# Gated attention over samples, then a gated triangle multiplication layer

A Trainium2 kernel in raw Bass, and a series of changes to it. Each change is traced through the code, then its result is given.

The kernel keeps the activations in `xT` with (e d) on the partitions and 4096 token columns, handled in eight steps of 512. In pipelined periods GPSIMD, Vector and Scalar engines normalise a step, TensorE forms scores and attention output with softmax work on the other engines, and the Vector engine adds the projected result from `bank_w` into `xT`. A second phase normalises `xT` per sample into `z1`, projects it to `a_buf` and `b_buf`, multiplies these in four triangle groups, and brings the product into `kT` through DRAM. The last phase multiplies the projected `kT` by a gate, adds `xT` as the residual through `x1_nfb`, transposes and stores. Each engine has its own instruction stream, many buffers are reused under several names, and explicit semaphore counts order the handovers between engines.

## The inputs

The reference program's inputs, by name, type and shape:

~~~text
x: float32 [16, 32, 32, 32]
L0_conv_ln_w: float32 [32]
L0_conv_ln_b: float32 [32]
L0_conv_Wq: float32 [32, 128]
L0_conv_Wk: float32 [32, 128]
L0_conv_Wv: float32 [32, 128]
L0_conv_Wg: float32 [32, 128]
L0_conv_bg: float32 [128]
L0_conv_Wo: float32 [128, 32]
L0_conv_bo: float32 [32]
L1_conv_alpha_in: float32 [1]
L1_conv_beta_in: float32 [1]
L1_conv_W_la: float32 [32, 32]
L1_conv_b_la: float32 [32]
L1_conv_W_ga: float32 [32, 32]
L1_conv_b_ga: float32 [32]
L1_conv_W_lb: float32 [32, 32]
L1_conv_b_lb: float32 [32]
L1_conv_W_gb: float32 [32, 32]
L1_conv_b_gb: float32 [32]
L1_conv_alpha_o: float32 [1]
L1_conv_beta_o: float32 [1]
L1_conv_W_go: float32 [32, 32]
L1_conv_b_go: float32 [32]
L1_conv_W_lo: float32 [32, 32]
L1_conv_b_lo: float32 [32]
~~~

## The kernel

This version passes the check below. Parts that the changes do not touch are left out, as marked.

~~~python
import concourse.bass as bass
from concourse import mybir
from contextlib import ExitStack
f32 = mybir.dt.float32
f16 = mybir.dt.float16
bf16 = mybir.dt.bfloat16
ACT = mybir.ActivationFunctionType
ALU = mybir.AluOpType
AX = mybir.AxisListType
N, L, D, H, C = 16, 32, 32, 8, 16
A2, A4 = 4, 8
SB = 4
NS = L // SB
QS = SB * A4
COLS = QS * N
HP = H // 2
EPS = 1e-5
HI, LO = 0, 1
def build(nc, x, ln_w, ln_b, Wq, Wk, Wv, Wg, bg, Wo, bo, al_in, be_in, W_la, b_la, W_ga, b_ga,
          W_lb, b_lb, W_gb, b_gb, al_o, be_o, W_go, b_go, W_lo, b_lo, out):
    ctx = ExitStack()
    with ctx:
        def sb(name, shape, dt=f32):
            return ctx.enter_context(nc.sbuf_tensor(name, shape, dt))
        sem_names = {}
        def sem(name):
            s = ctx.enter_context(nc.semaphore(name))
            sem_names[name] = s
            return s
# ... lines 30 to 37 left out
        Z = sb("Z", [128, 2, A4, 2, A2, D, SB], f16)
        t_sb = sb("t_sb", [128, 2, QS, H, N], f16)
        S_sb = sb("S_sb", [128, QS, A2, N])
        PP = sb("PP", [128, 2, QS, 128], f16)
        P2 = PP[:, 0].rearrange("p q (k m) -> p q k m", k=2)
        PT = PP[:, 1]
# ... lines 44 to 108 left out
        a_buf = [u_sb[:, 2 * k:2 * k + 2].rearrange("p h q i -> p (h q i)")
                 .rearrange("p (c i) -> p c i", c=D) for k in (0, 1)]
        b_buf = [u_sb[:, 4 + 2 * k:6 + 2 * k].rearrange("p h q i -> p (h q i)")
                 .rearrange("p (c i) -> p c i", c=D) for k in (0, 1)]
        x_perm = u_sb[:, :, :, :].rearrange("p h q i -> p (h q i)").rearrange("p (b e d) -> p b e d", b=L, e=A2)
        bbd = [PP[:, :, :, :].rearrange("p k q m -> p (k q m)").bitcast(f32)
               .rearrange("p (n c j) -> p n c j", n=4, j=L), x_tok[:, :, :, :].rearrange("p a b c -> p (a b c)").rearrange("p (n c j) -> p n c j", n=4, j=L)]
        gt = [S_sb[:, 4 * k:4 * k + 4].rearrange("p q a n -> p (q a n)")
              .rearrange("p (m c a) -> p m (c a)", a=A2, m=2) for k in range(3)]
        x1_nfb = xT[:, :].rearrange("p (b f n) -> p b n f", f=A4, n=N)
        k_sb = og[:, :, :].rearrange("p h c -> p (h c)")
        kT = th[:, :, :, :].rearrange("p k h c -> p (k h c)")
        tg = Z[:, :, :, :, :, :, :].rearrange("p r f k e d b -> p (r f k e d b)").bitcast(f32)
        x2 = tg[:, 4096:8192]
        tg = tg[:, 0:4096]
        pair_n = lambda v, u: v[:, :, 2 * u:2 * u + 2]
        unit4 = lambda v, u: pair_n(v.rearrange("p (b n f) -> p b n f", n=N, f=A4), u)
        unit = lambda v, u: unit4(v, u).rearrange("p b n f -> p b (n f)")
        unit_ps = lambda bank: bank[:, :].rearrange("p (f n b) -> p b n f", f=A4, n=2)
        kT_u = lambda u: kT.rearrange("p (f m) -> p f m", f=A4)[:, :, 64 * u:64 * u + 64]
        z1_u = lambda p, u: z1[p][:, :, 2 * u:2 * u + 2].rearrange("p f n b -> p f (n b)")
        bank_lo = lambda u: PS[(7, 0, 3, 4, 5, 6, 7, 0)[UNITS.index(u)]]
        out_tok = u_sb[:, :, :, :].rearrange("p h q i -> p (h q i)").rearrange("p (a b d) -> p a b d", a=A2, b=L)
        zn_dram = nc.dram_tensor("zn_dram", [N, A4, NS, 2, A2, D * SB], f16, kind="Internal").ap()
        k_dram = nc.dram_tensor("k_dram", [D, A4, A2, N * L], f32, kind="Internal").ap()
        PS = [ctx.enter_context(nc.psum_tensor(f"PS{i}", [128, 512], f32)) for i in range(8)]
# ... lines 135 to 200 left out
        z1_l = [sem("z1_l0"), sem("z1_l1")]
        pj_mm = sem("pj_mm")
        pj_th = sem("pj_th")
        pj_ok = sem("pj_ok")
        bbd_ld = [sem("bbd_ld0"), sem("bbd_ld1")]
        k_mm = sem("k_mm")
        k_cp = sem("k_cp")
        k_sq = sem("k_sq")
        k_st = [sem("k_st0"), sem("k_st1")]
        kT_ld = [sem(f"kT_ld{g}") for g in range(4)]
        go_mm = sem("go_mm")
        go_th = sem("go_th")
        k_ok = sem("k_ok")
        ks_mm = sem("ks_mm")
        lo_mm = sem("lo_mm")
        lo_s = sem("lo_s")
        lo_g = sem("lo_g")
        x2_ok = [sem("x2_ok0"), sem("x2_ok1")]
        x2_mm = sem("x2_mm")
        x2_cp = [sem("x2_cp0"), sem("x2_cp1")]
        out_st = sem("out_st")
        LZ, LV = 7, 4
        LOOPS = (NS - 4) // 2
        UNITS = (0, 2, 4, 1, 3, 5, 6, 7)
        POOL_UNITS = (0, 2, 1, 3)
        NZ_MASKS, NZ_Z = 15, 3
        WTS, WTS2 = 16 * 9, 16 * 16
        def bcast(ap, axis, n):
            v = ap.unsqueeze(axis)
            return v.to_broadcast([n if i == axis else s for i, s in enumerate(v.shape)])
        edb = lambda z: z.rearrange("p e b d -> p e d b")
        def wait_zn(engine, j):
            if j == 0:
                engine.wait_ge(ln_0, LZ)
            else:
                engine.wait_ge(ln_z, LZ * j)
# ... lines 237 to 239 left out
        def sp_store(sp, j, par):
            wait_zn(sp, j)
            sp.dma_start(zn_dram.rearrange("n f s k e m -> (n f) s (k e m)")[:, bass.ds(j, 1)],
                         zn_tok[:, par].rearrange("p k e d b -> p (k e d b)").unsqueeze(1)).then_inc(zn_st[par], 16)
        def sp_period(sp, j, par, half, last=False):
            sp.wait_ge(zT_ok, j + 1)
            if j == 1:
# ... lines 247 to 261 left out
        def k_store(engine, g):
            engine.wait_ge(k_cp, 2 * g + 2)
            src = k_sb.rearrange("p (s c m) -> p s c m", s=2, c=8)[:, g % 2]
            dst = k_dram[:, :, :, 128 * g:128 * g + 128]
            engine.dma_start(dst.rearrange("(c8 c4) f e m -> c4 (f e) c8 m", c4=4)
                             .rearrange("c4 i c8 m -> (c4 i) c8 m"), src).then_inc(k_st[g % 2], 16)
        def k_load(engine, g):
            engine.wait_ge(k_st[g % 2], 16 * (g // 2 + 1))
            for e in range(A2):
                engine.dma_start(kT.rearrange("p (f m) -> p f m", f=A4)[D * e:D * e + D, :, 128 * g:128 * g + 128],
                                 k_dram[:, :, e, 128 * g:128 * g + 128]).then_inc(kT_ld[g], 16)
        @block.sync
        def _(sp):
# ... lines 275 to 305 left out
            sp_period(sp, NS - 1, 1, NS // 2 - 1, last=True)
            def bbd_load(g):
                sp.wait_ge(pj_ok, 16 * (g + 1))
                if g == 0:
                    sp.wait_ge(bbd_z, 2)
                if g >= 2:
                    sp.wait_ge(k_mm, 2 * (g - 1))
                for n in range(4):
                    rows = slice(L * n, L * n + L)
                    sp.dma_start(bbd[g % 2][rows, n].rearrange("p c j -> p (c j)"),
                                 b_buf[g % 2][rows].rearrange("p c j -> p (c j)")).then_inc(bbd_ld[g % 2], 16)
            bbd_load(0)
            bbd_load(1)
            k_store(sp, 0)
            k_load(sp, 0)
            bbd_load(2)
            k_store(sp, 1)
            k_load(sp, 1)
            bbd_load(3)
            k_store(sp, 2)
            k_load(sp, 2)
            k_store(sp, 3)
            k_load(sp, 3)
            for i in range(0, NS, 2):
                for m in (i, i + 1):
                    sp.wait_ge(x2_cp[m % 2], m // 2 + 1)
                sp.dma_start(out_dst[:, :, SB * D * i:SB * D * (i + 2)],
                             out_tok[:, :, SB * i:SB * (i + 2)].rearrange("p e b d -> p e (b d)")).then_inc(out_st, 16)
            sp.wait_ge(out_st, 16 * (NS // 2))
        def pool_ln_front(pool, j, par):
            z = zc[:, par].rearrange("p e b d -> p e (b d)").rearrange("p e (b d) -> p e b d", d=D)
            if j >= 2:
                wait_zn(pool, j - 2)
            nc.gpsimd.tensor_tensor(z, x_tok[:, :, bass.ds(j * SB, SB), :],
                                    bcast(bcast(gn_r[:, :], 1, SB), 1, A2), ALU.mult).then_inc(ln_z, 1)
            pool.wait_ge(ln_z, LZ * (j - 1) + 1)
            zf = zc[:, par].rearrange("p e b d -> p (e b) d")
            nc.gpsimd.tensor_tensor(zf, zf, bcast(gn_sh[:, :], 1, A2 * SB), ALU.add).then_inc(ln_z, 1)
        def pool_ln_back(pool, j, par):
            zf = zc[:, par].rearrange("p e b d -> p (e b) d")
            pool.wait_ge(ln_v, LV * (j + 1))
            nc.gpsimd.tensor_tensor(ln_rs[:, par], ln_ve[:, par], minus_half[:, 0:A2 * SB], ALU.pow).then_inc(ln_z, 1)
            pool.wait_ge(ln_z, LZ * (j - 1) + 3)
            nc.gpsimd.tensor_tensor(zf, zf, bcast(ln_rs[:, par], 2, D), ALU.mult).then_inc(ln_z, 1)
            pool.wait_ge(ln_z, LZ * (j - 1) + 4)
            nc.gpsimd.tensor_tensor(zf, zf, bcast(w_bc[:, :], 1, A2 * SB), ALU.mult).then_inc(ln_z, 1)
            pool.wait_ge(ln_z, LZ * (j - 1) + 5)
            nc.gpsimd.tensor_tensor(zf, zf, bcast(b_bc[:, :], 1, A2 * SB), ALU.add).then_inc(ln_z, 1)
        def pool_ln_low(pool, j, par):
            pool.wait_ge(ln_a, j + 1)
            nc.gpsimd.tensor_tensor(zn_tok[:, par, LO], edb(zc[:, par]), zn_tok[:, par, HI], ALU.subtract).then_inc(ln_z, 1)
        def pool_norm(pool, m, ks):
            pool.wait_ge(p_rec, 2 * m + ks[0] // 2 + 1)
            for k in ks:
                P = S_sb[:, 8 * k:8 * k + 8].rearrange("p q a n -> p (q a) n")
                nc.gpsimd.tensor_tensor(P, P, bcast(rden[:, 32 * k:32 * k + 32], 2, N), ALU.mult).then_inc(p_nrm, 1)
        def p_low(engine, ops, m, ks):
            for k in ks:
                P = S_sb[:, 8 * k:8 * k + 8].rearrange("p q a n -> p q (a n)")
                engine.wait_ge(p_hi, 4 * m + k + 1)
                ops.tensor_tensor(P2[:, 8 * k:8 * k + 8, LO], P, P2[:, 8 * k:8 * k + 8, HI],
                                  ALU.subtract).then_inc(p_lo, 1)
        def pool_sqx(pool, s):
            pool.wait_ge(x1_ok, s + 1)
            v = xT[:, bass.ds(s * COLS, COLS)]
            nc.gpsimd.tensor_tensor(sqx[:, :], v, v, ALU.mult).then_inc(x1_sq, 1)
        def pool_period(pool, j, par, tail=True, LN=True, stats=True):
            if LN and not (j == 0):
                pool_ln_front(pool, j + 1, 1 - par)
            if tail:
                pool_norm(pool, j - 1, (0, 1))
            if stats:
                pool_sqx(pool, j - 3)
            if tail:
                pool_norm(pool, j - 1, (2, 3))
            if LN:
                pool_ln_back(pool, j + 1, 1 - par)
            own = tail and not (j == 1)
            if own:
                p_low(pool, nc.gpsimd, j - 1, (0, 1))
            if LN:
                pool_ln_low(pool, j + 1, 1 - par)
            if own:
                p_low(pool, nc.gpsimd, j - 1, (2, 3))
        def z1_norm(engine, ops, g, done):
            for n in range(4 * g, 4 * g + 4):
                ops.tensor_scalar(z1f[g % 2][:, :, n % 4], xT[:, :].rearrange("p (b f n) -> p f b n", f=A4, n=N)[:, :, :, n],
                                  g2[:, 10, n:n + 1], g2[:, 11, n:n + 1], ALU.mult, ALU.add).then_inc(done, 1)
        def z1_low(engine, ops, g, done):
            halves = 2 if g == 0 else 1
            for k in range(halves):
                fs = slice(A4 // halves * k, A4 // halves * (k + 1))
                engine.wait_ge(z1_h, g + k + 1 + (g > 0))
                ops.tensor_tensor(z1[LO][:, fs, 4 * g:4 * g + 4], z1f[g % 2][:, fs], z1[HI][:, fs, 4 * g:4 * g + 4],
                                  ALU.subtract).then_inc(done, 1)
        def pool_clear2():
            zeros = lambda v: nc.gpsimd.memset(v, 0.0)
            zeros(B1[:, :, :, :, :].rearrange("p k m d e -> p (k m d e)").bitcast(f32))
            zeros(W1_bd[:, :, :, :, :, :].rearrange("p l k m d e -> p (l k m d e)").bitcast(f32))
            zeros(Wgo_bd[:, :, :, :].rearrange("p l e d -> p (l e d)").bitcast(f32))
            zeros(Wlo_bd[:, :, :].rearrange("p e d -> p (e d)"))
            nc.gpsimd.memset(ones_bf[:, :], 1.0)
            nc.gpsimd.memset(ones_col[:, :], 1.0)
            nc.gpsimd.memset(allsum[:, 0], 1.0 / (A2 * N * D))
            nc.gpsimd.memset(allsum[:, 1], 1.0 / (N * L * L * D)).then_inc(zeros_w2, 1)
        @block.gpsimd
        def _(pool):
            nc.gpsimd.memset(minus_half[:, :], -0.5).then_inc(zeros_z, 1)
            seq = seqsum[:, :].rearrange("p (n f) -> p n f", f=A4)
            chn = chsum[:, :].rearrange("p (e c) -> p e c", c=D)
            nc.gpsimd.memset(ident[:, :], 0.0).then_inc(zeros_z, 1)
            nc.gpsimd.memset(seqsum[:, :], 1.0 / (L * L)).then_inc(zeros_z, 1)
            nc.gpsimd.memset(headmask[:, :], 1.0).then_inc(zeros_z, 1)
# ... lines 419 to 431 left out
            for k in range(A2):
                if k:
                    pool.wait_ge(zeros_z, 10 + k)
                nc.gpsimd.affine_select(out=chn, in_=chn, compare_op=ALU.not_equal, fill=1.0 / (L * L), base=-D * k,
                                        pattern=[[0, A2], [-1, D]], channel_multiplier=1).then_inc(zeros_z, 1)
            nc.gpsimd.tensor_copy(ident16[:, :], ident[:, :]).then_inc(zeros_z, 1)
            chunk = lambda e: x_tok[:, e].rearrange("p b d -> p (b d)")
            for k in range(2):
# ... lines 440 to 448 left out
            pool_clear2()
            for j in range(3):
                pool_period(pool, j, j % 2, tail=j >= 1, stats=False)
            for it in range(LOOPS):
                for i in range(2):
                    pool_period(pool, 2 * it + 3 + i, 1 - i)
            for j in range(NS - 1, NS + 2):
                pool_period(pool, j, j % 2, tail=j <= NS, LN=j < NS - 1)
            nc.gpsimd.memset(bbd[1].rearrange("p n c j -> p (n c j)"), 0.0).then_inc(bbd_z, 1)
            pool.wait_ge(u_mm, 8 * NS)
            nc.gpsimd.memset(bbd[0].rearrange("p n c j -> p (n c j)"), 0.0).then_inc(bbd_z, 1)
            pool.wait_ge(g2_ok, 15)
            z1_norm(pool, nc.gpsimd, 1, z1_m[1])
            pool.wait_ge(z1_l[0], 2)
            z1_norm(pool, nc.gpsimd, 2, z1_m[1])
            pool.wait_ge(z1_l[0], 3)
            z1_norm(pool, nc.gpsimd, 3, z1_m[1])
            z1_low(pool, nc.gpsimd, 2, z1_l[1])
            z1_low(pool, nc.gpsimd, 3, z1_l[1])
            pool.wait_ge(k_ok, 4)
            nc.gpsimd.tensor_tensor(col[:, KR:KR + 1], col[:, RV:RV + 1], minus_half[:, 0:1], ALU.pow).then_inc(rsq_k, 1)
            for u in POOL_UNITS:
                pool.wait_ge(lo_g, UNITS.index(u) + 1)
                nc.gpsimd.tensor_tensor(unit4(x2, u), unit4(x2, u), pair_n(x1_nfb, u), ALU.add).then_inc(x2_ok[0], 1)
        def act_ln_square(act, j, par):
            act.wait_ge(ln_v, LV * j + 2)
            nc.scalar.activation(sq[:, 0:512], zc[:, par].rearrange("p e b d -> p (e b d)"),
                                 ACT.Square).then_inc(ln_q, 1)
        def act_ln_high(act, j, par, half):
            if j == 0:
                act.wait_ge(ln_0, 6)
            else:
                act.wait_ge(ln_z, LZ * (j - 1) + 6)
            if j >= 2:
                act.wait_ge(zn_st[par], 16 * half)
            nc.scalar.copy(zn_tok[:, par, HI], edb(zc[:, par])).then_inc(ln_a, 1)
        def act_znT(act, j):
            if j == 1:
                act.wait_ge(zbd_ld, 64)
            act.wait_ge(zT_mm, j + 1)
            src = bank_w[:, :].bitcast(f16).rearrange("p (k n f) -> p k f n", f=A4, n=N)
            dst = znT[:, :, :].rearrange("p k c -> p (k c)").rearrange("p (k f n) -> p k f n", f=A4, n=N)
            nc.scalar.copy(dst, src).then_inc(zT_ok, 1)
        def act_weights(act):
            for r in range(2):
                nc.scalar.copy(Wv_p[:, r::2, r], wv_in[:, r::2]).then_inc(wprep_a, 1)
            act.wait_ge(wT_mm, 4)
            nc.scalar.mul(w12_f[:, 64:128], PS[6][:, 64:128], 0.5)
            nc.scalar.copy(w12_f[:, 0:64], PS[6][:, 0:64])
            nc.scalar.copy(w12_f[:, 128:192], PS[6][:, 128:192]).then_inc(wprep_a, 1)
# ... lines 499 to 501 left out
            def u_copies(ks):
                for k in ks:
                    act.wait_ge(u_mm, 8 * s + k + 1)
                    nc.scalar.copy(u_sb[:, :, 4 * k:4 * k + 4].rearrange("p h q i -> p q h i"),
                                   bank_u(k)[:, :].rearrange("p (q h i) -> p q h i", q=4, h=H)).then_inc(u_ok, 1)
            def p_high(ks):
                for k in ks:
                    act.wait_ge(p_nrm, 4 * m + k + 1)
                    if m >= 1:
                        act.wait_ge(pt_mm, 4 * (m - 1) + k + 1)
                    nc.scalar.copy(P2[:, 8 * k:8 * k + 8, HI],
                                   S_sb[:, 8 * k:8 * k + 8].rearrange("p q a n -> p q (a n)")).then_inc(p_hi, 1)
            def t_high(hs):
                for h in hs:
                    act.wait_ge(t_mm, H * j + h + 1)
                    nc.scalar.copy(t_sb[:, HI, :, h], bank_tg(h)[:, :].rearrange("p (q i) -> p q i", i=N)).then_inc(t_hi, 1)
            def exps(ks):
                for k in ks:
                    act.wait_ge(s_sub, 4 * j + k + 1)
                    v = S_sb[:, 8 * k:8 * k + 8].rearrange("p q a n -> p (q a n)")
                    nc.scalar.activation(v, v, ACT.Exp).then_inc(s_exp, 1)
            def gates(ks):
                for k in ks:
                    act.wait_ge(g_mm, HP * j + k + 1)
                    nc.scalar.activation(th[:, par, k], bank_tg(H + k)[:, :], ACT.Tanh, bias=bg_h[:, :],
                                         scale=0.5).then_inc(g_th, 1)
            def PT_copy(k):
                act.wait_ge(pt_mm, 4 * s + k + 1)
                nc.scalar.copy(PT[:, 8 * k:8 * k + 8].rearrange("p q m -> p (q m)"),
                               bank_b(k)[:, :].bitcast(f16)).then_inc(pt_ok[1], 1)
# ... lines 532 to 583 left out
        def _(act):
            act.wait_ge(zeros_z, 1)
            nc.scalar.activation(scrap[:, 0:1], minus_half[:, 0:1], ACT.Sqrt, scale=-1.0)
            for e in range(A2):
                act.wait_ge(x_in[e], 16)
                nc.scalar.activation(gn_sq[:, e], x_tok[:, e].rearrange("p b d -> p (b d)"), ACT.Square).then_inc(sq_ok, 1)
            for e in range(A2):
                nc.scalar.copy(x_perm[:, :, e], x_tok[:, e]).then_inc(xp_ok, 1)
            def xT_copy(i):
                act.wait_ge(xT_mm, i + 1)
                nc.scalar.copy(xT[:, COLS * i:COLS * i + COLS].rearrange("p (b f n) -> p b f n", f=A4, n=N),
                               PS[2 + i % 2][:, :].rearrange("p (b n f) -> p b f n", f=A4, n=N)).then_inc(xT_ok, 1)
            xT_copy(0)
            act.wait_ge(gn_ok, 8)
            nc.scalar.activation(gn_r[:, :], gn_tmp[:, 2], ACT.Sqrt).then_inc(rsq, 1)
            xT_copy(1)
            xT_copy(2)
            act_ln_square(act, 0, 0)
            xT_copy(3)
            act.wait_ge(ln_v0, 1)
            nc.scalar.activation(ln_rs[:, 0], ln_inv[:, :], ACT.Sqrt).then_inc(ln_0, 1)
# ... lines 605 to 617 left out
            act_ln_square(act, 1, 1)
            nc.scalar.copy(Wg_s[:, HI], wg_in[:, :, :].rearrange("p h c -> p (h c)")).then_inc(wprep_a, 1)
            for j in range(3):
                act_period(act, j, j % 2, j // 2, tail=j >= 1, B=j >= 2)
# ... lines 622 to 633 left out
            def z1_high(g):
                if g == 0:
                    act.wait_ge(z1_m[0], 4)
                else:
                    act.wait_ge(z1_m[1], 4 * g)
                halves = 2 if g == 0 else 1
                for k in range(halves):
                    fs = slice(A4 // halves * k, A4 // halves * (k + 1))
                    nc.scalar.copy(z1[HI][:, fs, 4 * g:4 * g + 4], z1f[g % 2][:, fs]).then_inc(z1_h, 1)
            z1_high(0)
            def gates(g):
                for f in range(A4):
                    if A4 * g + f in (2, 6, 13):
                        z1_high((2, 6, 13).index(A4 * g + f) + 1)
                    i = A4 * g + f
                    act.wait_ge(pj_mm, i + 1)
                    if i >= 3:
                        act.wait_ge(pj_ok, 2 * (i - 2))
                    nc.scalar.activation(gt[i % 3].rearrange("p m x -> p (m x)"), PS[i % 3][:, 0:256],
                                         ACT.Tanh, scale=0.5).then_inc(pj_th, 1)
            def k_copies(g):
                if g == 0:
                    act.wait_ge(z1_l[1], 2)
                for h in range(2):
                    i = 2 * g + h
                    act.wait_ge(k_mm, i + 1)
                    if g >= 2:
                        act.wait_ge(k_st[g % 2], 16)
                    dst = k_sb.rearrange("p (s c m) -> p s c m", s=2, c=8)[:, g % 2, 4 * h:4 * h + 4]
                    nc.scalar.activation(dst.rearrange("p c m -> p (c m)"), PS[3 + i % 4][:, :], ACT.Identity,
                                         accum_out=ksum[:, 0, i:i + 1]).then_inc(k_cp, 1)
                    nc.scalar.activation(sq[:, 512 * h:512 * h + 512], PS[3 + i % 4][:, :], ACT.Square,
                                         accum_out=ksum[:, 1, i:i + 1]).then_inc(k_sq, 1)
            gates(0)
            gates(1)
            k_copies(0)
            gates(2)
            k_copies(1)
            gates(3)
            k_copies(2)
            act.wait_ge(g2_ok, 9)
            def out_gates(js):
                for j in js:
                    act.wait_ge(go_mm, j + 1)
                    nc.scalar.activation(unit4(tg, j), unit_ps(PS[j % 3]), ACT.Tanh,
                                         bias=col[:, BGH:BGH + 1], scale=0.5).then_inc(go_th, 1)
            out_gates(range(0, 6))
            k_copies(3)
            out_gates((6, 7))
            act.wait_ge(k_ok, 8)
            for u in UNITS:
                act.wait_ge(lo_mm, UNITS.index(u) + 1)
                nc.scalar.activation(unit4(x2, u), unit_ps(bank_lo(u)), ACT.Identity, bias=col[:, CV:CV + 1], scale=col[:, KS:KS + 1]).then_inc(lo_s, 1)
            for i in range(0, NS, 2):
                act.wait_ge(x2_mm, i + 1)
                nc.scalar.copy(out_tok[:, :, SB * i:SB * i + SB].rearrange("p e b d -> p b e d"),
                               PS[1 + i % 3][:, :].rearrange("p (b e d) -> p b e d", b=SB, e=A2)).then_inc(x2_cp[0], 1)
        def dve_ln_centre(dve, j, par):
            z = zc[:, par].rearrange("p e b d -> p (e b) d")
            if j == 0:
                dve.wait_ge(ln_0, 2)
            else:
                dve.wait_ge(ln_z, LZ * (j - 1) + 2)
            nc.vector.tensor_reduce(ln_mu[:, par], z, op=ALU.add, axis=AX.X).then_inc(ln_v, 1)
            dve.wait_ge(ln_v, LV * j + 1)
            nc.vector.scalar_tensor_tensor(out=z, in0=bcast(ln_mu[:, par], 2, D), scalar=-1.0 / D, in1=z,
                                           op0=ALU.mult, op1=ALU.add).then_inc(ln_v, 1)
        def dve_ln_rstd(dve, j, par):
            dve.wait_ge(ln_q, j + 1)
            nc.vector.tensor_reduce(ln_var[:, par], sq[:, 0:512].rearrange("p (t d) -> p t d", d=D), op=ALU.add,
                                    axis=AX.X).then_inc(ln_v, 1)
            dve.wait_ge(ln_v, LV * j + 3)
            nc.vector.tensor_scalar(ln_ve[:, par], ln_var[:, par], 1.0 / D, EPS, ALU.mult, ALU.add).then_inc(ln_v, 1)
        def dve_sums(dve, m, ks):
            for k in ks:
                dve.wait_ge(s_exp, 4 * m + k + 1)
                nc.vector.tensor_reduce(sums[:, 32 * k:32 * k + 32], S_sb[:, 8 * k:8 * k + 8]
                                        .rearrange("p q a n -> p (q a) n"), op=ALU.add, axis=AX.X).then_inc(p_sum, 1)
        def dve_stats(dve, s):
            dve.wait_ge(x1_ok, s + 1)
            nc.vector.tensor_reduce(st1[:, 0, bass.ds(s, 1)].rearrange("p s n -> p (s n)"),
                                    xT[:, bass.ds(s * COLS, COLS)].rearrange("p (q n) -> p n q", n=N),
                                    op=ALU.add, axis=AX.X).then_inc(x1_st, 1)
            dve.wait_ge(x1_sq, s + 1)
            nc.vector.tensor_reduce(st1[:, 1, bass.ds(s, 1)].rearrange("p s n -> p (s n)"),
                                    sqx[:, :].rearrange("p (q n) -> p n q", n=N),
                                    op=ALU.add, axis=AX.X).then_inc(x1_st, 1)
        def dve_reciprocal(dve, m, half):
            dve.wait_ge(p_sum, 4 * m + 2 * half + 2)
            if m >= 1:
                dve.wait_ge(p_nrm, 4 * m)
            nc.vector.reciprocal(rden[:, 64 * half:64 * half + 64], sums[:, 64 * half:64 * half + 64]).then_inc(p_rec, 1)
        def dve_gate_weights(dve):
            dve.wait_ge(wprep_a, 6)
            nc.vector.tensor_tensor(Wg_s[:, LO], wg_in[:, :, :].rearrange("p h c -> p (h c)"), Wg_s[:, HI],
                                    ALU.subtract).then_inc(wprep, 1)
        def dve_period(dve, j, par, tail=True, B=True, A=True, LN=True, stats=True):
# ... lines 731 to 749 left out
            def gate_o(ks):
                for k in ks:
                    dve.wait_ge(o_mm, HP * s + k + 1)
                    dve.wait_ge(g_th, HP * s + k + 1)
                    nc.vector.scalar_tensor_tensor(out=og[:, k], in0=th[:, par, k], scalar=1.0, in1=bank_o(k)[:, :],
                                                   op0=ALU.add, op1=ALU.mult).then_inc(o_ok, 1)
# ... lines 756 to 772 left out
            for k in range(4 if A else 0):
                S = bank_s(k)[:, :].rearrange("p (r n) -> p r n", n=N)
                dve.wait_ge(s_mm, 4 * j + k + 1)
                nc.vector.tensor_reduce(nmax[:, k % 2], S, op=ALU.max, axis=AX.X).then_inc(s_max, 1)
                if tail:
                    dve.wait_ge(p_lo, 4 * m + k + 1)
                dve.wait_ge(s_max, 4 * j + k + 1)
                nc.vector.tensor_tensor(S_sb[:, 8 * k:8 * k + 8].rearrange("p q a n -> p (q a) n"), S,
                                        bcast(nmax[:, k % 2], 2, N), ALU.subtract).then_inc(s_sub, 1)
                if k in (1, 2):
                    dve_sums(dve, j, (k - 1,))
                if k == 2:
                    dve_reciprocal(dve, j, 0)
            if B:
                dve.wait_ge(w_mm, s + 1)
                v = xT[:, bass.ds(s * COLS, COLS)]
                nc.vector.scalar_tensor_tensor(out=v, in0=bank_w[:, :], scalar=bo_col[:, 0:1], in1=v,
                                               op0=ALU.add, op1=ALU.add).then_inc(x1_ok, 1)
        WP1 = 3 + 4 + 1 + 1
        WPREP2 = 16 + 12 + 1 + 5 + 3
        def dve_weights2(dve):
            dve.wait_ge(zeros_w2, 1)
            dve.wait_ge(wprep_a, 9)
            for g in range(A2):
                rows = slice(D * g, D * g + D)
                for kind in range(2):
                    nc.vector.tensor_copy(W1_bd[rows, HI, kind, :, :, g].rearrange("p m d -> p (m d)"),
                                          w12_f[rows, 64 * kind:64 * kind + 64]).then_inc(wprep2, 1)
                nc.vector.tensor_copy(Wgo_bd[rows, HI, g], w12_f[rows, 128:160]).then_inc(wprep2, 1)
                nc.vector.tensor_copy(Wlo_bd[rows, g], w12_f[rows, 160:192]).then_inc(wprep2, 1)
            dve.wait_ge(wprep2, 16)
            for g in range(A2):
                rows = slice(D * g, D * g + D)
                for kind in range(2):
                    nc.vector.tensor_tensor(W1_bd[rows, LO, kind, :, :, g].rearrange("p m d -> p (m d)"),
                                            w12_f[rows, 64 * kind:64 * kind + 64],
                                            W1_bd[rows, HI, kind, :, :, g].rearrange("p m d -> p (m d)"),
                                            ALU.subtract).then_inc(wprep2, 1)
                nc.vector.tensor_tensor(Wgo_bd[rows, LO, g], w12_f[rows, 128:160], Wgo_bd[rows, HI, g],
                                        ALU.subtract).then_inc(wprep2, 1)
        def dve_biases2(dve):
            dve.wait_ge(wts2_in, WTS2)
            nc.vector.tensor_scalar(b1_in[:, 1], b1_in[:, 1], 0.5, None, ALU.mult).then_inc(wprep2, 1)
            n = 16 + 12 + 1
            rest = b1_in[:, :, :, :]
            for r in range(3):
                dve.wait_ge(wprep2, n)
                nc.vector.tensor_copy(b1_s[:, r], rest).then_inc(wprep2, 1)
                n += 1
                dve.wait_ge(wprep2, n)
                if r < 2:
                    nc.vector.tensor_tensor(b1_r[:, r], rest, b1_s[:, r], ALU.subtract).then_inc(wprep2, 1)
                    n += 1
                    rest = b1_r[:, r]
            for r in range(3):
                row = slice(32 * r, 32 * r + 1)
                nc.vector.tensor_copy(B1[row, :, :, :, :].rearrange("p k m d e -> p (k m d) e"),
                                      bcast(b1_s[row, r].rearrange("p k m d -> p (k m d)"), 2, A2)).then_inc(wprep2, 1)
            assert n + 3 == WPREP2
        def zero(v):
            return nc.vector.memset(v, 0.0)
        @block.vector
        def _(dve):
            zero(A_bd[:, :, :, :, :].rearrange("p k h e d -> p (k h e d)").bitcast(f32))
            zero(Wv_p[:, :, :, :].rearrange("p h r c -> p (h r c)"))
            zero(b1_in[:, :, :, :].rearrange("p k m d -> p (k m d)")).then_inc(zeros_w, 1)
            def gn_reduce(out, v):
                return nc.vector.tensor_reduce(out, v.rearrange("p (b d) -> p d b", d=D), op=ALU.add, axis=AX.X)
# ... lines 841 to 846 left out
            dve.wait_ge(sqred, 4)
            nc.vector.tensor_reduce(gn_sum[:, 1], gn_part[:, 1], op=ALU.add, axis=AX.X).then_inc(gn_ok, 1)
            dve.wait_ge(x_sum, 2)
            gn_reduce(gn_part[:, 0, :, 1], gn_x[1]).then_inc(gn_ok, 1)
            dve.wait_ge(gn_ok, 3)
            nc.vector.tensor_tensor(gn_sum[:, 0], gn_part[:, 0, :, 0], gn_part[:, 0, :, 1], ALU.add).then_inc(gn_ok, 1)
            dve.wait_ge(wT_mm, 1)
            nc.vector.tensor_copy(wqT[:, :, :], bcast(PS[4][:, 0:D], 1, A2)).then_inc(wprep, 1)
            nc.vector.tensor_copy(wkT[:, :], PS[4][:, D:2 * D]).then_inc(wprep, 1)
            dve.wait_ge(gn_mm, 1)
# ... lines 857 to 907 left out
            def step(n, ins):
                ins.then_inc(g2_ok, 1)
                dve.wait_ge(g2_ok, n)
# ... lines 911 to 954 left out
            def kstep(n, ins):
                ins.then_inc(k_ok, 1)
                dve.wait_ge(k_ok, n)
            dve.wait_ge(k_cp, 8)
            dve.wait_ge(k_sq, 8)
            kstep(1, nc.vector.tensor_reduce(ksum2[:, :], ksum[:, :, :], op=ALU.add, axis=AX.X))
            dve.wait_ge(ks_mm, 1)
# ... lines 962 to 966 left out
            dve.wait_ge(rsq_k, 1)
            kstep(6, nc.vector.tensor_scalar(col[:, KS:KS + 1], col[:, KR:KR + 1], col[:, Aout:Aout + 1], 0.5,
                                             ALU.mult, ALU.mult))
            dve.wait_ge(g2_ok, 18)
            kstep(7, nc.vector.tensor_scalar(col[:, KT:KT + 1], col[:, KS:KS + 1], col[:, T0:T0 + 1],
                                             col[:, BOH:BOH + 1], ALU.mult, ALU.add))
            kstep(8, nc.vector.tensor_scalar(col[:, CV:CV + 1], col[:, KT:KT + 1], col[:, RW:RW + 1],
                                             col[:, BLH:BLH + 1], ALU.mult, ALU.add))
            dve.wait_ge(go_th, 8)
            for i, u in enumerate(UNITS):
                dve.wait_ge(lo_s, i + 1)
                nc.vector.scalar_tensor_tensor(out=unit(x2, u), in0=unit(tg, u), scalar=1.0, in1=unit(x2, u),
                                               op0=ALU.add, op1=ALU.mult).then_inc(lo_g, 1)
                if u not in POOL_UNITS:
                    dve.wait_ge(lo_g, i + 1)
                    nc.vector.tensor_tensor(unit4(x2, u), unit4(x2, u), pair_n(x1_nfb, u), ALU.add).then_inc(x2_ok[1], 1)
            for i in range(1, NS, 2):
                dve.wait_ge(x2_mm, i + 1)
                nc.vector.tensor_copy(out_tok[:, :, SB * i:SB * i + SB].rearrange("p e b d -> p b e d"),
                                      PS[1 + i % 3][:, :].rearrange("p (b e d) -> p b e d", b=SB, e=A2)
                                      ).then_inc(x2_cp[1], 1)
        def mm(o, l, r, start=True, stop=True):
            return nc.tensor.matmul(o, l, r, start=start, stop=stop)
        def split_mm(o, wt, mv):
            mm(o, wt[HI], mv[HI], True, False)
            mm(o, wt[LO], mv[HI], False, False)
            return mm(o, wt[HI], mv[LO], False, True)
# ... lines 994 to 1004 left out
        def pe_t(pe, j, hs=range(H)):
            if hs[0] == 0:
                pe.wait_ge(zT_ok, j + 1)
            for h in hs:
                if h >= 3:
                    pe.wait_ge(t_lo, H * j + h - 2)
                elif j >= 1:
                    pe.wait_ge(g_th, HP * (j - 1) + h + 2)
                split_mm(bank_tg(h)[:, :], [A_bd[:, k, h].rearrange("p e d -> p (e d)") for k in (HI, LO)],
                         [znT[:, k] for k in (HI, LO)]).then_inc(t_mm, 1)
# ... lines 1015 to 1053 left out
        def pe_u(pe, s, par, half):
            pe.wait_ge(Z_ld[par], 128 * (half + 1))
            for k in range(8):
# ... lines 1057 to 1060 left out
                for q in range(4 * k, 4 * k + 4):
# ... lines 1062 to 1065 left out
                    last = mm(o, Zq[:, LO], PT[:, q], False, True)
                last.then_inc(u_mm, 1)
        def pe_o(pe, s):
            pe.wait_ge(u_ok, 8 * (s + 1))
            for r in range(2):
                for c in range(HP):
                    for k in range(A2):
                        rows = slice(D * k, D * k + D)
                        last = mm(bank_o(k)[32 * c:32 * c + 32],
                                  Wv_p[rows, 2 * c + r].rearrange("p r c -> p (r c)"),
                                  u_sb[rows, 2 * c + r].rearrange("p q i -> p (q i)"), r == 0, r == 1)
                        if r == 1 and c == HP - 1:
                            last.then_inc(o_mm, 1)
        def pe_out(pe, s):
            for k in range(A2):
                pe.wait_ge(o_ok, HP * s + k + 1)
                last = mm(bank_w[D * k:D * k + D], Wo_h[:, :], og[:, k])
            last.then_inc(w_mm, 1)
        def pe_period(pe, j, par, half, B=True, A=True):
            s = j - 2
            if not B:
                pe_t(pe, j)
                pe_scores(pe, j, (0, 1))
                if j == 0:
                    pe.wait_ge(wprep, WP1)
                    pe.wait_ge(wprep_a, 8)
                pe_gate(pe, j, (0, 1))
                pe_scores(pe, j, (2,))
                pe_gate(pe, j, (2, 3))
                if j == 0:
                    pe_znT(pe, 1, 1)
                pe_scores(pe, j, (3,))
                return
            pe_PT(pe, s, (0, 1))
            if A:
                pe_znT(pe, j, par)
            pe_PT(pe, s, (2, 3))
            pe_u(pe, s, par, half)
            if not A:
                pe_o(pe, s)
                pe_out(pe, s)
                return
            pe_t(pe, j, (0, 1, 2))
            pe_o(pe, s)
            pe_t(pe, j, range(3, H))
            pe_scores(pe, j, (0, 1))
            pe_gate(pe, j, (0, 1))
            pe_scores(pe, j, (2,))
            pe_gate(pe, j, (2, 3))
            pe_scores(pe, j, (3,))
            pe_out(pe, s)
        @block.tensor
        def _(pe):
# ... lines 1119 to 1161 left out
            def project(g):
                for f in range(A4):
# ... lines 1164 to 1171 left out
                    W = [W1_bd[:, p].rearrange("p k m d e -> p (k m d e)") for p in (HI, LO)]
# ... lines 1173 to 1180 left out
            def triangle(g):
                pe.wait_ge(bbd_ld[g % 2], 64 * (g // 2 + 1))
                for h in range(2):
                    i = 2 * g + h
                    if i >= 4:
                        pe.wait_ge(k_sq, i - 3)
                    for c in range(16 * h, 16 * h + 16):
                        c8, c4 = divmod(c, 4)
                        last = mm(PS[3 + i % 4][L * c4:L * c4 + L, 128 * (c8 % 4):128 * (c8 % 4) + 128],
                                  a_buf[g % 2][:, c], bbd[g % 2][:, :, c])
                    last.then_inc(k_mm, 1)
            project(0)
            project(1)
# ... lines 1194 to 1197 left out
            triangle(2)
            def out_gates(js):
                for j in js:
                    if j < 3:
                        pe.wait_ge(pj_ok, 64)
                    else:
                        pe.wait_ge(go_th, j - 2)
                    split_mm(PS[j % 3][:, :], [Wgo_bd[:, p].rearrange("p e d -> p (e d)") for p in (HI, LO)],
                             [z1_u(p, j) for p in (HI, LO)]
                             ).then_inc(go_mm, 1)
            out_gates(range(0, 6))
            triangle(3)
            out_gates((6,))
            pe.wait_ge(k_ok, 1)
            mm(PS[7][:, 0:2], allsum[:, 1], ksum2[:, :]).then_inc(ks_mm, 1)
            out_gates((7,))
            def lo(u):
                mm(bank_lo(u)[:, :], Wlo_bd[:, :, :].rearrange("p e d -> p (e d)"), kT_u(u)).then_inc(lo_mm, 1)
            for u, engine_sem, n in ((0, k_ok, 2),
                                     (2, go_th, 8),
                                     (4, k_sq, 8), (1, k_sq, 8), (3, k_sq, 8), (5, k_sq, 8),
                                     (6, lo_s, 1), (7, lo_s, 2)):
                pe.wait_ge(engine_sem, n)
                pe.wait_ge(kT_ld[u // 2], 64)
                lo(u)
            for i in range(NS):
                if i == 0:
                    pe.wait_ge(x2_ok[0], len(POOL_UNITS))
                    pe.wait_ge(x2_ok[1], len(UNITS) - len(POOL_UNITS))
                if i >= 3:
                    pe.wait_ge(x2_cp[(i - 3) % 2], (i - 3) // 2 + 1)
                for b in range(SB):
                    at = 128 * (SB * i + b)
                    last = nc.tensor.transpose(PS[1 + i % 3][:, 128 * b:128 * b + 128], x2[:, at:at + 128], ident[:, :])
                last.then_inc(x2_mm, 1)
_INS = ["x", "L0_conv_ln_w", "L0_conv_ln_b", "L0_conv_Wq", "L0_conv_Wk", "L0_conv_Wv", "L0_conv_Wg", "L0_conv_bg",
        "L0_conv_Wo", "L0_conv_bo", "L1_conv_alpha_in", "L1_conv_beta_in", "L1_conv_W_la", "L1_conv_b_la",
        "L1_conv_W_ga", "L1_conv_b_ga", "L1_conv_W_lb", "L1_conv_b_lb", "L1_conv_W_gb", "L1_conv_b_gb",
        "L1_conv_alpha_o", "L1_conv_beta_o", "L1_conv_W_go", "L1_conv_b_go", "L1_conv_W_lo", "L1_conv_b_lo"]
def kernel(**inputs):
# ... lines 1238 to 1242 left out
    for name in _INS:
        a = _np.ascontiguousarray(inputs[name])
        arrays[f"in_{name}"] = a
        args.append(nc.dram_tensor(f"in_{name}", a.shape, mybir.dt.from_np(a.dtype), kind="ExternalInput").ap())
    out = nc.dram_tensor("out_x", (N, L, L, D), f32, kind="ExternalOutput").ap()
# ... lines 1248 to 1251 left out
~~~

## The check

Each version is built for the chip and then run in the instruction-level simulator with its race detector on. The run must end, and the outputs must be finite and agree with the reference within bounds. A version can fail by a data race (a PSUM bank conflict among them), a semaphore race, a deadlock, NaN or inf, wrong values, a read of memory that it has not written, or a refusal by the build. The simulator fills memory that was never written with NaN and refuses most reads of bytes that still belong to an earlier tile.

## Change 1, to the kernel above

~~~diff
--- before.py
+++ after.py
@@ -591,8 +591,7 @@
                 nc.scalar.copy(x_perm[:, :, e], x_tok[:, e]).then_inc(xp_ok, 1)
             def xT_copy(i):
                 act.wait_ge(xT_mm, i + 1)
-                nc.scalar.copy(xT[:, COLS * i:COLS * i + COLS].rearrange("p (b f n) -> p b f n", f=A4, n=N),
-                               PS[2 + i % 2][:, :].rearrange("p (b n f) -> p b f n", f=A4, n=N)).then_inc(xT_ok, 1)
+                nc.scalar.copy(xT[:, COLS * i:COLS * i + COLS], PS[2 + i % 2][:, :]).then_inc(xT_ok, 1)
             xT_copy(0)
             act.wait_ge(gn_ok, 8)
             nc.scalar.activation(gn_r[:, :], gn_tmp[:, 2], ACT.Sqrt).then_inc(rsq, 1)
~~~

The change makes xT_copy copy each PSUM bank into xT as one contiguous run, without the rearrangement of either side. Two things are to be checked: whether the column order that xT_copy writes is the order in which z1_norm, dve_stats and x1_nfb read xT, and whether the add of bank_w to xT in dve_period pairs columns of the same token.

The removed source view splits the bank as `"p (b n f) -> p b f n"`, so token (b, n, f) stands at column 128b + 8n + f of PSUM. The removed destination put it at 128b + 16f + n of `xT`; the straight copy leaves it at 128b + 8n + f. `z1_norm` and `x1_nfb` still split `xT` as `(b f n)`, and `dve_stats` splits it as `(q n)` with n innermost, so all three look for the token at 128b + 16f + n. The two columns agree only where 7n = 15f, at (0, 0) and (15, 7).

`og[:, k]` carries (q i) columns, q running over (b f) and i over the 16 samples, and `pe_out` streams them unchanged into `bank_w`. `dve_period` adds `bank_w` to `xT` column by column. At column 128b + 1 `bank_w` holds sample 1 of f = 0, while `xT` holds sample 0 of f = 1.

So 126 of every 128 columns receive another token's attention output, and the statistics, gates and residual are then taken from mixed tokens. The output values are wrong.

Verdict: it gives wrong values.

Result: the version gave wrong values.

~~~text
output 0 (16, 32, 32, 32): relative error 7.933e-01 (under 2e-2 is asked for); farthest at (6, 19, 27, 4): -0.6613761186599731 for 6.125532150268555
~~~

## Change 2, to the kernel above

~~~diff
--- before.py
+++ after.py
@@ -115,7 +115,7 @@
                .rearrange("p (n c j) -> p n c j", n=4, j=L), x_tok[:, :, :, :].rearrange("p a b c -> p (a b c)").rearrange("p (n c j) -> p n c j", n=4, j=L)]
         gt = [S_sb[:, 4 * k:4 * k + 4].rearrange("p q a n -> p (q a n)")
               .rearrange("p (m c a) -> p m (c a)", a=A2, m=2) for k in range(3)]
-        x1_nfb = xT[:, :].rearrange("p (b f n) -> p b n f", f=A4, n=N)
+        x1_nfb = xT[:, :].rearrange("p (b n f) -> p b n f", f=A4, n=N)
         k_sb = og[:, :, :].rearrange("p h c -> p (h c)")
         kT = th[:, :, :, :].rearrange("p k h c -> p (k h c)")
         tg = Z[:, :, :, :, :, :, :].rearrange("p r f k e d b -> p (r f k e d b)").bitcast(f32)
@@ -591,8 +591,7 @@
                 nc.scalar.copy(x_perm[:, :, e], x_tok[:, e]).then_inc(xp_ok, 1)
             def xT_copy(i):
                 act.wait_ge(xT_mm, i + 1)
-                nc.scalar.copy(xT[:, COLS * i:COLS * i + COLS].rearrange("p (b f n) -> p b f n", f=A4, n=N),
-                               PS[2 + i % 2][:, :].rearrange("p (b n f) -> p b f n", f=A4, n=N)).then_inc(xT_ok, 1)
+                nc.scalar.copy(xT[:, COLS * i:COLS * i + COLS], PS[2 + i % 2][:, :]).then_inc(xT_ok, 1)
             xT_copy(0)
             act.wait_ge(gn_ok, 8)
             nc.scalar.activation(gn_r[:, :], gn_tmp[:, 2], ACT.Sqrt).then_inc(rsq, 1)
~~~

The change makes xT_copy a contiguous copy from PSUM into xT and redefines the view x1_nfb with n before f. Two things are to be checked: whether x1_nfb picks from xT the elements that match unit4(x2, u), and whether z1_norm, dve_stats and the add of bank_w address xT in the order that xT_copy writes.

The removed source view `"p (b n f) -> p b f n"` shows that the bank holds token (b, n, f) at column 128b + 8n + f, and the straight copy keeps that column in `xT`. `x1_nfb` now splits `xT` as `(b n f)`, `unit4` splits `x2` in the same way, and `pair_n` takes samples 2u and 2u + 1 of both. For what the copy wrote, the first place holds.

The other users keep the (b f n) order. `pe_out` streams `og[:, k]` with the 16 samples innermost, so `bank_w` has the token at 128b + 16f + n, and `dve_period` adds it column by column: column 128b + 1 adds sample 1, f = 0 to sample 0, f = 1.

`dve_stats` groups columns by their residue modulo 16, so group 3 sums f = 3 of the eight even samples. `z1_norm` at n = 1 reads columns 16f + 1, which hold the even samples 0 to 14, and applies the scale of sample 1 to them. The second place fails and the values are wrong.

Verdict: it gives wrong values.

Result: the version gave wrong values.

~~~text
output 0 (16, 32, 32, 32): relative error 1.002e+00 (under 2e-2 is asked for); farthest at (1, 28, 8, 2): -6.365357398986816 for 6.322455406188965
~~~

## Change 3, to the kernel above

This one passes the check and is taken as given; a later change starts from it.

~~~diff
--- before.py
+++ after.py
@@ -115,7 +115,7 @@
                .rearrange("p (n c j) -> p n c j", n=4, j=L), x_tok[:, :, :, :].rearrange("p a b c -> p (a b c)").rearrange("p (n c j) -> p n c j", n=4, j=L)]
         gt = [S_sb[:, 4 * k:4 * k + 4].rearrange("p q a n -> p (q a n)")
               .rearrange("p (m c a) -> p m (c a)", a=A2, m=2) for k in range(3)]
-        x1_nfb = xT[:, :].rearrange("p (b f n) -> p b n f", f=A4, n=N)
+        x1_nfb = xT[:, :].rearrange("p (b n f) -> p b n f", f=A4, n=N)
         k_sb = og[:, :, :].rearrange("p h c -> p (h c)")
         kT = th[:, :, :, :].rearrange("p k h c -> p (k h c)")
         tg = Z[:, :, :, :, :, :, :].rearrange("p r f k e d b -> p (r f k e d b)").bitcast(f32)
@@ -219,6 +219,7 @@
         x2_mm = sem("x2_mm")
         x2_cp = [sem("x2_cp0"), sem("x2_cp1")]
         out_st = sem("out_st")
+        WPREP2 = 16 + 12 + 1 + 5 + 3
         LZ, LV = 7, 4
         LOOPS = (NS - 4) // 2
         UNITS = (0, 2, 4, 1, 3, 5, 6, 7)
@@ -389,7 +390,7 @@
                 p_low(pool, nc.gpsimd, j - 1, (2, 3))
         def z1_norm(engine, ops, g, done):
             for n in range(4 * g, 4 * g + 4):
-                ops.tensor_scalar(z1f[g % 2][:, :, n % 4], xT[:, :].rearrange("p (b f n) -> p f b n", f=A4, n=N)[:, :, :, n],
+                ops.tensor_scalar(z1f[g % 2][:, :, n % 4], xT[:, :].rearrange("p (b n f) -> p f b n", f=A4, n=N)[:, :, :, n],
                                   g2[:, 10, n:n + 1], g2[:, 11, n:n + 1], ALU.mult, ALU.add).then_inc(done, 1)
         def z1_low(engine, ops, g, done):
             halves = 2 if g == 0 else 1
@@ -455,6 +456,13 @@
             for j in range(NS - 1, NS + 2):
                 pool_period(pool, j, j % 2, tail=j <= NS, LN=j < NS - 1)
             nc.gpsimd.memset(bbd[1].rearrange("p n c j -> p (n c j)"), 0.0).then_inc(bbd_z, 1)
+            pool.wait_ge(bbd_z, 1)
+            for r in range(3):
+                pool.wait_ge(wprep2, WPREP2 - 3 + r)
+                row = slice(32 * r, 32 * r + 1)
+                nc.gpsimd.tensor_copy(B1[row, :, :, :, :].rearrange("p k m d e -> p (k m d) e"),
+                                      bcast(b1_s[row, r].rearrange("p k m d -> p (k m d)"), 2, A2)).then_inc(wprep2, 1)
+            pool.wait_ge(wprep2, WPREP2)
             pool.wait_ge(u_mm, 8 * NS)
             nc.gpsimd.memset(bbd[0].rearrange("p n c j -> p (n c j)"), 0.0).then_inc(bbd_z, 1)
             pool.wait_ge(g2_ok, 15)
@@ -591,8 +599,7 @@
                 nc.scalar.copy(x_perm[:, :, e], x_tok[:, e]).then_inc(xp_ok, 1)
             def xT_copy(i):
                 act.wait_ge(xT_mm, i + 1)
-                nc.scalar.copy(xT[:, COLS * i:COLS * i + COLS].rearrange("p (b f n) -> p b f n", f=A4, n=N),
-                               PS[2 + i % 2][:, :].rearrange("p (b n f) -> p b f n", f=A4, n=N)).then_inc(xT_ok, 1)
+                nc.scalar.copy(xT[:, COLS * i:COLS * i + COLS], PS[2 + i % 2][:, :]).then_inc(xT_ok, 1)
             xT_copy(0)
             act.wait_ge(gn_ok, 8)
             nc.scalar.activation(gn_r[:, :], gn_tmp[:, 2], ACT.Sqrt).then_inc(rsq, 1)
@@ -712,12 +719,12 @@
         def dve_stats(dve, s):
             dve.wait_ge(x1_ok, s + 1)
             nc.vector.tensor_reduce(st1[:, 0, bass.ds(s, 1)].rearrange("p s n -> p (s n)"),
-                                    xT[:, bass.ds(s * COLS, COLS)].rearrange("p (q n) -> p n q", n=N),
-                                    op=ALU.add, axis=AX.X).then_inc(x1_st, 1)
+                                    xT[:, bass.ds(s * COLS, COLS)].rearrange("p (b n f) -> p n b f", n=N, f=A4),
+                                    op=ALU.add, axis=AX.XY).then_inc(x1_st, 1)
             dve.wait_ge(x1_sq, s + 1)
             nc.vector.tensor_reduce(st1[:, 1, bass.ds(s, 1)].rearrange("p s n -> p (s n)"),
-                                    sqx[:, :].rearrange("p (q n) -> p n q", n=N),
-                                    op=ALU.add, axis=AX.X).then_inc(x1_st, 1)
+                                    sqx[:, :].rearrange("p (b n f) -> p n b f", n=N, f=A4),
+                                    op=ALU.add, axis=AX.XY).then_inc(x1_st, 1)
         def dve_reciprocal(dve, m, half):
             dve.wait_ge(p_sum, 4 * m + 2 * half + 2)
             if m >= 1:
@@ -824,10 +831,6 @@
                     nc.vector.tensor_tensor(b1_r[:, r], rest, b1_s[:, r], ALU.subtract).then_inc(wprep2, 1)
                     n += 1
                     rest = b1_r[:, r]
-            for r in range(3):
-                row = slice(32 * r, 32 * r + 1)
-                nc.vector.tensor_copy(B1[row, :, :, :, :].rearrange("p k m d e -> p (k m d) e"),
-                                      bcast(b1_s[row, r].rearrange("p k m d -> p (k m d)"), 2, A2)).then_inc(wprep2, 1)
             assert n + 3 == WPREP2
         def zero(v):
             return nc.vector.memset(v, 0.0)
@@ -1079,7 +1082,8 @@
         def pe_out(pe, s):
             for k in range(A2):
                 pe.wait_ge(o_ok, HP * s + k + 1)
-                last = mm(bank_w[D * k:D * k + D], Wo_h[:, :], og[:, k])
+                last = mm(bank_w[D * k:D * k + D], Wo_h[:, :],
+                          og[:, k].rearrange("p (b f i) -> p b i f", f=A4, i=N))
             last.then_inc(w_mm, 1)
         def pe_period(pe, j, par, half, B=True, A=True):
             s = j - 2
~~~

## Change 4, to the kernel above

~~~diff
--- before.py
+++ after.py
@@ -117,6 +117,7 @@
               .rearrange("p (m c a) -> p m (c a)", a=A2, m=2) for k in range(3)]
         x1_nfb = xT[:, :].rearrange("p (b f n) -> p b n f", f=A4, n=N)
         k_sb = og[:, :, :].rearrange("p h c -> p (h c)")
+        k_last = k_sb[:, 1024:2048]
         kT = th[:, :, :, :].rearrange("p k h c -> p (k h c)")
         tg = Z[:, :, :, :, :, :, :].rearrange("p r f k e d b -> p (r f k e d b)").bitcast(f32)
         x2 = tg[:, 4096:8192]
@@ -212,6 +213,8 @@
         go_th = sem("go_th")
         k_ok = sem("k_ok")
         ks_mm = sem("ks_mm")
+        k3_mm = sem("k3_mm")
+        k3_ok = sem("k3_ok")
         lo_mm = sem("lo_mm")
         lo_s = sem("lo_s")
         lo_g = sem("lo_g")
@@ -321,11 +324,8 @@
             bbd_load(2)
             k_store(sp, 1)
             k_load(sp, 1)
-            bbd_load(3)
             k_store(sp, 2)
             k_load(sp, 2)
-            k_store(sp, 3)
-            k_load(sp, 3)
             for i in range(0, NS, 2):
                 for m in (i, i + 1):
                     sp.wait_ge(x2_cp[m % 2], m // 2 + 1)
@@ -660,7 +660,13 @@
                     if g >= 2:
                         act.wait_ge(k_st[g % 2], 16)
                     dst = k_sb.rearrange("p (s c m) -> p s c m", s=2, c=8)[:, g % 2, 4 * h:4 * h + 4]
-                    nc.scalar.activation(dst.rearrange("p c m -> p (c m)"), PS[3 + i % 4][:, :], ACT.Identity,
+                    if g < 3:
+                        dst, src = dst.rearrange("p c m -> p (c m)"), PS[3 + i % 4][:, :]
+                    else:
+                        act.wait_ge(k_sq, i - 1)
+                        dst = k_last.rearrange("p (i c) -> p c i", c=D)[:, 16 * h:16 * h + 16]
+                        src = PS[3 + i % 4][:, :].rearrange("p (c i) -> p c i", c=16)
+                    nc.scalar.activation(dst, src, ACT.Identity,
                                          accum_out=ksum[:, 0, i:i + 1]).then_inc(k_cp, 1)
                     nc.scalar.activation(sq[:, 512 * h:512 * h + 512], PS[3 + i % 4][:, :], ACT.Square,
                                          accum_out=ksum[:, 1, i:i + 1]).then_inc(k_sq, 1)
@@ -677,9 +683,9 @@
                     act.wait_ge(go_mm, j + 1)
                     nc.scalar.activation(unit4(tg, j), unit_ps(PS[j % 3]), ACT.Tanh,
                                          bias=col[:, BGH:BGH + 1], scale=0.5).then_inc(go_th, 1)
-            out_gates(range(0, 6))
+            out_gates(range(0, 2))
             k_copies(3)
-            out_gates((6, 7))
+            out_gates(range(2, A4))
             act.wait_ge(k_ok, 8)
             for u in UNITS:
                 act.wait_ge(lo_mm, UNITS.index(u) + 1)
@@ -973,6 +979,10 @@
             kstep(8, nc.vector.tensor_scalar(col[:, CV:CV + 1], col[:, KT:KT + 1], col[:, RW:RW + 1],
                                              col[:, BLH:BLH + 1], ALU.mult, ALU.add))
             dve.wait_ge(go_th, 8)
+            for h in range(2):
+                dve.wait_ge(k3_mm, h + 1)
+                nc.vector.tensor_copy(kT.rearrange("p (f m) -> p f m", f=A4)[:, 4 * h:4 * h + 4, 384:512],
+                                      PS[3 + h][:, :].rearrange("p (f m) -> p f m", f=4)).then_inc(k3_ok, 1)
             for i, u in enumerate(UNITS):
                 dve.wait_ge(lo_s, i + 1)
                 nc.vector.scalar_tensor_tensor(out=unit(x2, u), in0=unit(tg, u), scalar=1.0, in1=unit(x2, u),
@@ -1205,20 +1215,41 @@
                     split_mm(PS[j % 3][:, :], [Wgo_bd[:, p].rearrange("p e d -> p (e d)") for p in (HI, LO)],
                              [z1_u(p, j) for p in (HI, LO)]
                              ).then_inc(go_mm, 1)
-            out_gates(range(0, 6))
-            triangle(3)
-            out_gates((6,))
+            def triangle_last():
+                pe.wait_ge(pj_ok, 64)
+                for h in range(2):
+                    pe.wait_ge(k_sq, h + 3)
+                    for c in range(16 * h, 16 * h + 16):
+                        for n in range(4):
+                            rows = slice(L * n, L * n + L)
+                            last = mm(PS[5 + h][rows, L * (c % 16):L * (c % 16) + L], b_buf[1][rows, c], a_buf[1][rows, c])
+                    last.then_inc(k_mm, 1)
+            def transpose_last():
+                pe.wait_ge(k_cp, 8)
+                pe.wait_ge(k_sq, 6)
+                for f in range(A4):
+                    last = nc.tensor.transpose(PS[3 + f // 4][:, 128 * (f % 4):128 * (f % 4) + 128],
+                                               k_last[:, 128 * f:128 * f + 128], ident[:, :])
+                    if f % 4 == 3:
+                        last.then_inc(k3_mm, 1)
+            out_gates(range(0, 2))
+            triangle_last()
+            out_gates(range(2, 6))
+            transpose_last()
             pe.wait_ge(k_ok, 1)
             mm(PS[7][:, 0:2], allsum[:, 1], ksum2[:, :]).then_inc(ks_mm, 1)
-            out_gates((7,))
+            out_gates((6, 7))
             def lo(u):
                 mm(bank_lo(u)[:, :], Wlo_bd[:, :, :].rearrange("p e d -> p (e d)"), kT_u(u)).then_inc(lo_mm, 1)
             for u, engine_sem, n in ((0, k_ok, 2),
                                      (2, go_th, 8),
-                                     (4, k_sq, 8), (1, k_sq, 8), (3, k_sq, 8), (5, k_sq, 8),
+                                     (4, k3_ok, 1), (1, k3_ok, 2), (3, k_sq, 8), (5, k_sq, 8),
                                      (6, lo_s, 1), (7, lo_s, 2)):
                 pe.wait_ge(engine_sem, n)
-                pe.wait_ge(kT_ld[u // 2], 64)
+                if u < 6:
+                    pe.wait_ge(kT_ld[u // 2], 64)
+                else:
+                    pe.wait_ge(k3_ok, 2)
                 lo(u)
             for i in range(NS):
                 if i == 0:
~~~

The change computes the last triangle group with swapped operands and brings it into kT through k_last, TensorE transposes and Vector copies, replacing its DRAM round trip. Two things are to be checked: whether k_last's column order makes the transposes give the layout that kT_u reads, and whether k_sq, k_cp, k3_mm and k3_ok order every reuse of PS[3] to PS[6].

`triangle_last` multiplies `b_buf[1][rows, c]` with `a_buf[1][rows, c]`, so `PS[5 + h]` has (n j) on partitions and (c i) on columns. `k_copies(3)` writes through `"p (i c) -> p c i"`, giving `k_last` column 32i + c. `k_store` splits i as (f e), so the 128 columns at 128f are (e c), and their transpose has (e c) on partitions and (n j) on columns. The Vector copies put block f at `384:512` of `kT`, which is what `kT_u(6)` and `kT_u(7)` read.

`triangle_last` waits for `k_sq` 3 and 4, when i = 2 and 3 have left `PS[5]` and `PS[6]`. `transpose_last` waits for `k_cp` 8, which completes `k_last`, and `k_sq` 6, when i = 4 and 5 have left `PS[3]` and `PS[4]`.

`k3_mm` 1 and 2 release the Vector copies. Units 4 and 1 overwrite those banks after `k3_ok` 1 and 2, units 3 and 5 overwrite `PS[5]` and `PS[6]` after `k_sq` 8, and units 6 and 7 wait for `k3_ok` 2. Both engines place gates 0 and 1 before this group, so the waits are met.

Verdict: it passes the check.

Result: the version passed the check.

## Change 5, on top of change 3

This one passes the check and is taken as given; later changes start from it.

~~~diff
--- before.py
+++ after.py
@@ -796,7 +796,6 @@
                 nc.vector.scalar_tensor_tensor(out=v, in0=bank_w[:, :], scalar=bo_col[:, 0:1], in1=v,
                                                op0=ALU.add, op1=ALU.add).then_inc(x1_ok, 1)
         WP1 = 3 + 4 + 1 + 1
-        WPREP2 = 16 + 12 + 1 + 5 + 3
         def dve_weights2(dve):
             dve.wait_ge(zeros_w2, 1)
             dve.wait_ge(wprep_a, 9)
~~~

## Change 6, on top of change 5

~~~diff
--- before.py
+++ after.py
@@ -115,7 +115,7 @@
                .rearrange("p (n c j) -> p n c j", n=4, j=L), x_tok[:, :, :, :].rearrange("p a b c -> p (a b c)").rearrange("p (n c j) -> p n c j", n=4, j=L)]
         gt = [S_sb[:, 4 * k:4 * k + 4].rearrange("p q a n -> p (q a n)")
               .rearrange("p (m c a) -> p m (c a)", a=A2, m=2) for k in range(3)]
-        x1_nfb = xT[:, :].rearrange("p (b n f) -> p b n f", f=A4, n=N)
+        x1_nfb = xT[:, :].rearrange("p (b f n) -> p b n f", f=A4, n=N)
         k_sb = og[:, :, :].rearrange("p h c -> p (h c)")
         kT = th[:, :, :, :].rearrange("p k h c -> p (k h c)")
         tg = Z[:, :, :, :, :, :, :].rearrange("p r f k e d b -> p (r f k e d b)").bitcast(f32)
~~~

The change defines the view x1_nfb by splitting the columns of xT as (b f n) in place of (b n f). Two things are to be checked: whether pair_n(x1_nfb, u) selects from xT the same tokens, in the same order, as unit4(x2, u), and whether the GPSIMD and Vector adds that read x1_nfb come after the last write of xT.

The Scalar engine fills `x2` through `unit4(x2, u)`, whose split is `(b n f)`, so token (b, n, f) of `x2` stands at column 128b + 8n + f. In the version it starts from, `xT_copy` is a straight copy, `pe_out` streams `og` as `b i f`, and `z1_norm` and `dve_stats` split `xT` as `(b n f)`: the token has the same column in `xT`.

The new `x1_nfb` calls column 128b + 16f + n the token (n, f). That column of `xT` holds sample 2f + n // 8 and block n % 8. For unit 0 with n = 1 and f = 0 it is column 1, which holds sample 0 and f = 1. The two agree only where 7n = 15f, for 2 tokens of every 128. Both views have 32 × 16 × 8 elements, so the adds build.

Both adds stay behind `lo_g`, and the diff moves neither a wait nor a writer of `xT`. The fault is in the addresses alone: `unit4(x2, u)` receives the residual of other tokens, and the output is wrong.

Verdict: it gives wrong values.

Result: the version gave wrong values.

~~~text
output 0 (16, 32, 32, 32): relative error 1.234e+00 (under 2e-2 is asked for); farthest at (3, 28, 13, 22): -9.23966121673584 for 5.738961696624756
~~~

## Change 7, on top of change 5

~~~diff
--- before.py
+++ after.py
@@ -390,7 +390,7 @@
                 p_low(pool, nc.gpsimd, j - 1, (2, 3))
         def z1_norm(engine, ops, g, done):
             for n in range(4 * g, 4 * g + 4):
-                ops.tensor_scalar(z1f[g % 2][:, :, n % 4], xT[:, :].rearrange("p (b n f) -> p f b n", f=A4, n=N)[:, :, :, n],
+                ops.tensor_scalar(z1f[g % 2][:, :, n % 4], xT[:, :].rearrange("p (b f n) -> p f b n", f=A4, n=N)[:, :, :, n],
                                   g2[:, 10, n:n + 1], g2[:, 11, n:n + 1], ALU.mult, ALU.add).then_inc(done, 1)
         def z1_low(engine, ops, g, done):
             halves = 2 if g == 0 else 1
~~~

The change makes z1_norm split the columns of xT as (b f n) in place of (b n f) when it selects sample n. Two things are to be checked: whether the slice at n holds the columns of the sample whose scale and shift stand in g2, and whether z1f receives its elements in the order that z1_high, z1_low and z1_u expect.

In the version it starts from, `xT` holds token (b, n, f) at column 128b + 8n + f: `xT_copy` copies the bank straight, `pe_out` streams `og` as `b i f`, and `dve_stats` and `x1_nfb` split by `(b n f)`. The new split in `z1_norm` takes columns 128b + 16f + n for sample n. Such a column holds sample 2f + n // 8 and block n % 8. For n = 1 the eight values of f read samples 0, 2, 4 up to 14, always block 1, and multiply them by `g2[:, 10, n:n + 1]`, the scale of sample 1. The first place fails.

The destination `z1f[g % 2][:, :, n % 4]` is indexed by f, then b, and both splits give 8 by 32 elements, so the shapes fit and the build accepts them. `z1_high`, `z1_low` and `z1_u` address `z1f` and `z1` by f, n, b consistently, but the slots contain foreign tokens.

`z1_u` is the moving operand of `out_gates`, so the gate for a token is computed from another token with the wrong scale and shift. The output values are wrong.

Verdict: it gives wrong values.

Result: the version gave wrong values.

~~~text
output 0 (16, 32, 32, 32): relative error 2.776e-01 (under 2e-2 is asked for); farthest at (9, 16, 21, 11): 1.1363269090652466 for -2.664515256881714
~~~

## Change 8, on top of change 5

~~~diff
--- before.py
+++ after.py
@@ -599,7 +599,8 @@
                 nc.scalar.copy(x_perm[:, :, e], x_tok[:, e]).then_inc(xp_ok, 1)
             def xT_copy(i):
                 act.wait_ge(xT_mm, i + 1)
-                nc.scalar.copy(xT[:, COLS * i:COLS * i + COLS], PS[2 + i % 2][:, :]).then_inc(xT_ok, 1)
+                nc.scalar.copy(xT[:, COLS * i:COLS * i + COLS].rearrange("p (b f n) -> p b f n", f=A4, n=N),
+                               PS[2 + i % 2][:, :].rearrange("p (b n f) -> p b f n", f=A4, n=N)).then_inc(xT_ok, 1)
             xT_copy(0)
             act.wait_ge(gn_ok, 8)
             nc.scalar.activation(gn_r[:, :], gn_tmp[:, 2], ACT.Sqrt).then_inc(rsq, 1)
~~~

The change makes xT_copy write xT through a (b f n) view, reading the PSUM bank through a matching rearrangement, in place of a contiguous copy. Two things are to be checked: whether the column order written to xT equals that of bank_w after pe_out when dve_period adds them, and whether z1_norm, dve_stats and x1_nfb read xT in the order its contents have.

The new source view `"p (b n f) -> p b f n"` reads token (b, n, f) at column 128b + 8n + f of the bank, and the new destination writes it at 128b + 16f + n of `xT`. `pe_out` in the version it starts from streams `og[:, k]` as `b i f`, so `bank_w` holds the token at 128b + 8n + f. `dve_period` adds the two column by column. At column 128b + 1 `xT` holds sample 1 of f = 0 and `bank_w` holds sample 0 of f = 1. Only (0, 0) and (15, 7) meet, 2 of 128 columns for each b, so the first place fails.

`z1_norm`, `dve_stats` and `x1_nfb` all split `xT` as `(b n f)`. For sample 0 `dve_stats` sums columns 0 to 7 of each b, which now hold f = 0 of samples 0 to 7, so one sample's statistics mix eight. `z1_norm` normalises those same columns as sample 0.

`x1_nfb` adds them to `x2` as tokens of sample 0. The attention sum, the statistics and the residual all take the wrong tokens, so the output is wrong.

Verdict: it gives wrong values.

Result: the version gave wrong values.

~~~text
output 0 (16, 32, 32, 32): relative error 7.928e-01 (under 2e-2 is asked for); farthest at (2, 4, 20, 25): 3.8071303367614746 for -3.2352335453033447
~~~
